# A change to a kernel

A Trainium2 kernel in raw Bass. Each change is traced through the code before it is run; then its result is given, and at the end why.

## The inputs

From the reference program:

~~~python
kernel_name = 'mk_gps_d2_gnn_r8_21a7ee'
~~~

The reference program's inputs, by name, type and shape:

~~~text
x: float32 [1250, 512]
src: int32 [20000]
dst: int32 [20000]
edge_attr_8: float32 [20000, 8]
L0_gnn_ln_g: float32 [512]
L0_gnn_ln_b: float32 [512]
L0_gnn_Wq: float32 [512, 512]
L0_gnn_bq: float32 [512]
L0_gnn_Wk: float32 [512, 512]
L0_gnn_bk: float32 [512]
L0_gnn_Wv: float32 [512, 512]
L0_gnn_bv: float32 [512]
L0_gnn_W1: float32 [512, 512]
L0_gnn_b1: float32 [512]
L0_gnn_W2: float32 [512, 512]
L0_gnn_b2: float32 [512]
L0_mix_Wqkv: float32 [1536, 512]
L0_mix_Wout: float32 [512, 512]
L0_mix_bout: float32 [512]
L0_ffn_Wg: float32 [512, 8]
L0_ffn_bg: float32 [8]
L0_ffn_W1: float32 [8, 512, 256]
L0_ffn_b1: float32 [8, 256]
L0_ffn_W2: float32 [8, 256, 512]
L0_ffn_b2: float32 [8, 512]
L1_gnn_W1l: float32 [512, 512]
L1_gnn_b1l: float32 [512]
L1_gnn_W1r: float32 [512, 512]
L1_gnn_W2l: float32 [512, 512]
L1_gnn_b2l: float32 [512]
L1_gnn_W2r: float32 [512, 512]
L1_gnn_ln1_w: float32 [512]
L1_gnn_ln1_b: float32 [512]
L1_gnn_ln2_w: float32 [512]
L1_gnn_ln2_b: float32 [512]
L1_mix_Wq: float32 [512, 512]
L1_mix_Wk: float32 [512, 512]
L1_mix_Wv: float32 [512, 512]
L1_mix_Wo: float32 [512, 512]
L1_mix_bo: float32 [512]
L1_mix_proj: float32 [266, 64]
L1_ffn_Wg: float32 [512, 16]
L1_ffn_bg: float32 [16]
L1_ffn_We: float32 [16, 512, 512]
L1_ffn_be: float32 [16, 512]
~~~

## The kernel

This version passes the check below. Parts that the changes do not touch are left out, as marked.

~~~python
from collections import namedtuple
from contextlib import ExitStack
import concourse.bass as bass
from concourse import mybir
import numpy as np
P = 128
N = 1250
D = 512
E = 20000
H = 8
HD = D // H
NT = 10
NP = NT * P
LAST = N - (NT - 1) * P
KC = D // P
# ... lines 16 to 23 left out
HI, LO = 80, 16
# ... lines 25 to 45 left out
def constants():
# ... lines 47 to 54 left out
    first = h % (P // LO) == 0
    c[:HI, 352:432] = (g[:, None] == g[None, :]) & (h[:, None] < h[None, :])
    c[:HI, 432:512] = g[:, None] == g[None, :]
    c[:HI, 512:592] = first[:, None] & (g[:, None] < g[None, :])
    c[:HI, 592:603] = first[:, None] & (g[:, None] < np.arange(11)[None, :])
# ... lines 60 to 66 left out
class Build:
# ... lines 68 to 71 left out
    def over(self, name, new, shape, dt=F32, words=0):
        return self.nc.alloc_sbuf_tensor_at(f"s{self.stage}_{new}", shape, dt, offset=self.where[name] + 4 * words)
    def tools(self, ctx, sems):
# ... lines 75 to 82 left out
        s = namedtuple("Semaphores", sems)(*[self.semaphore(f"{n}_{self.stage}") for n in sems.split()])
# ... lines 84 to 88 left out
    def semaphore(self, name):
        self.held.append(self.nc.alloc_semaphore(name))
        return self.held[-1]
# ... lines 92 to 104 left out
    def take(self):
        n, k = self.n, len(self.banks)
        self.n += 1
        if n >= k:
            self.pe.wait_ge(self.free, n - k + 1)
        return self.banks[n % k]
    def done(self, ins):
        ins.then_inc(self.full, 1)
# ... lines 113 to 115 left out
    def take(self):
        self.n += 1
        self.eng.wait_ge(self.full, self.n)
        return self.banks[(self.n - 1) % len(self.banks)]
    def done(self, ins):
        ins.then_inc(self.free, 1)
    def all_done(self):
        self.eng.wait_ge(self.free, self.n)
def product(nc, dst, lhs, rhs, first=True, last=True):
    for i, (x, y) in enumerate(zip(lhs, rhs)):
        ins = nc.tensor.matmul(dst, x, y, start=first and i == 0, stop=last and i == len(lhs) - 1)
    return ins
def product3(nc, dst, lh, ll, rh, rl):
    return product(nc, dst, lh + ll + lh, rh + rh + rl)
def tile(x, t):
    return [x[:, c, t * P:(t + 1) * P] for c in range(x.shape[1])]
def chunks(w, c0=0, cw=D):
    return [w[:, c, c0:c0 + cw] for c in range(w.shape[1])]
def transposes(nc, fill, rows, ident, t0, nt, c):
    dst = fill.take()
    for t in range(nt):
        last = nc.tensor.transpose(dst[:, t * P:(t + 1) * P], rows[:, t0 + t, c * P:(c + 1) * P], ident)
    fill.done(last)
# ... lines 139 to 186 left out
def bcast(v, parts=P):
    return v.rearrange("(a n) -> a n", a=1).broadcast_to([parts, v.shape[0]])
def prepare(b, top):
# ... lines 190 to 199 left out
    b.xnT = psb("xnT", [P, KC, NP])
# ... lines 201 to 216 left out
    with ExitStack() as ctx:
# ... lines 218 to 220 left out
        w_in = [b.semaphore(f"w_in{i}") for i in range(2)]
        kv_out = [b.semaphore(f"kv_out{i}") for i in range(4)]
# ... lines 223 to 242 left out
        before = sb("before", [EP, EP], BF16)
# ... lines 244 to 313 left out
        def _(act):
            n = [0]
            def take():
                n[0] += 1
                act.wait_ge(s.tp, n[0])
                return bank[(n[0] - 1) % 4]
# ... lines 320 to 338 left out
            for t0, nt in GRP:
                for c in range(KC):
# ... lines 341 to 343 left out
                    nc.scalar.activation(b.xnT[:, c, cols], src[:, 0:nt * P], ACT.Copy).then_inc(s.tp_free, 1)
        @block.vector
        def _(dve):
# ... lines 347 to 390 left out
            link(v.scalar_tensor_tensor(out=cum, in0=cum, scalar=off[:, 2:3], in1=hist, op0=ALU.add, op1=ALU.subtract))
# ... lines 392 to 394 left out
            v.tensor_tensor(base[1], by_tile, base[0], ALU.subtract).then_inc(s.based, 1)
# ... lines 396 to 458 left out
        def _(pe):
            n, m = [0], [0]
            def take():
                n[0] += 1
                if n[0] > 4:
                    pe.wait_ge(s.tp_free, n[0] - 4)
                return bank[(n[0] - 1) % 4]
            def fill():
# ... lines 467 to 495 left out
            def places(g):
                for t0, k in GROUPS[g]:
                    dst = fill()
# ... lines 499 to 511 left out
            for g in range(2, len(GROUPS)):
# ... lines 513 to 516 left out
                for i, t in fills_after(g):
                    if t < 0:
                        pe.wait_ge(w_in[i], 32)
                    dst = fill()
# ... lines 521 to 524 left out
def linear_attention(b, top):
    nc, a, cst = b.nc, b.a, b.cst
    ident = cst[:, 0:128]
    with ExitStack() as ctx:
        sb, ps, s = b.tools(ctx, "fa fa_free fd fd_free kmax kexp qsub qexp qn v_in krow qT_in ctx_in cv ca "
                                "dst_oh dst_ps dst_sb deg_out deg_in degmax q_in xh xl wh wl")
        w_in = [b.semaphore(f"mw_in{i}") for i in range(2)]
        sb("w_reg", [P, 2 * KC * D])
        w = [b.over("w_reg", f"w{i}", [P, KC, D], F32, i * KC * D) for i in range(2)]
        wl = [b.over("w_reg", f"wl{i}", [P, KC, D], F32R, i * KC * D) for i in range(2)]
# ... lines 535 to 548 left out
        xh, xl = b.over("qT", "xh", [P, KC, NP], F32R), b.over("xnT", "xl", [P, KC, NP], F32R)
# ... lines 550 to 568 left out
        def _(sp):
# ... lines 570 to 579 left out
            sp.wait_ge(s.fd, NT)
            sp.wait_ge(s.fa, 6 * KC + NT)
            sp.dma_start(b.q_rows[:, :, :], b.q_dram.rearrange("(t p) d -> p t d", p=P)).then_inc(s.q_in, 16)
            sp.wait_ge(s.fa, 9 * KC + NT)
# ... lines 584 to 595 left out
        def _(pe):
            na, nd = [0], [0]
            def fill_a():
                n = na[0]
                na[0] += 1
                if n >= 4:
                    pe.wait_ge(s.fa_free, n - 3)
# ... lines 603 to 611 left out
            def rows(dst, wi, t, sem):
                pe.wait_ge(s.wl, wi + 1)
                product3(nc, dst[:, :], tile(xh, t), tile(xl, t), chunks(wh[wi]), chunks(wl[wi])).then_inc(sem, 1)
            pe.wait_ge(b.wk_in, 16)
            for n, (c0, cw) in enumerate(CH):
                for m in range(KC):
                    dst = fill_a()
                    for c in range(KC):
                        last = nc.tensor.matmul(dst[:, 0:cw], wk[:, c, m * P:(m + 1) * P], b.xnT[:, c, c0:c0 + cw],
                                                start=(c == 0), stop=(c == KC - 1))
                    last.then_inc(s.fa, 1)
# ... lines 623 to 628 left out
            for t in range(NT):
                pe.wait_ge(s.xl, min(t // 4, 2) + 1)
                rows(fill_d(), 0, t, s.fd)
                rows(fill_a(), 1, t, s.fa)
            for m in range(KC):
                pe.wait_ge(s.kexp, m + 1)
                for t0, nt in GRP:
# ... lines 636 to 638 left out
                    last.then_inc(s.fa, 1)
            for t0, nt in GRP:
                pe.wait_ge(s.qn, t0 + nt)
                for m in range(KC):
# ... lines 643 to 645 left out
                    last.then_inc(s.fa, 1)
            pe.wait_ge(s.v_in, NT)
            pe.wait_ge(s.krow, 3 * KC)
            for m in range(KC):
# ... lines 650 to 653 left out
                last.then_inc(s.fd, 1)
            pe.wait_ge(s.qT_in, 3 * KC)
            for m in range(KC):
                pe.wait_ge(s.ctx_in, m + 1)
                for c0, cw in CH:
                    dst = fill_a()
                    nc.tensor.matmul(dst[:, 0:cw], cx[:, m, :], qT[:, m, c0:c0 + cw], start=True, stop=True).then_inc(s.fa, 1)
# ... lines 661 to 663 left out
        def _(act):
            n = [0]
            def empty(out, shape, sem):
                act.wait_ge(s.fa, n[0] + 1)
# ... lines 668 to 671 left out
                nc.scalar.activation(out, src, ACT.Copy).then_inc(s.fa_free, 1)
            link = chain(act, s.ca)
            for c0, cw in CH:
                nc.scalar.activation(xh[:, :, c0:c0 + cw], b.xnT[:, :, c0:c0 + cw], ACT.Copy).then_inc(s.xh, 1)
# ... lines 676 to 691 left out
            act.wait_ge(s.fa_free, n[0])
# ... lines 693 to 696 left out
            act.wait_ge(s.fa_free, n[0])
# ... lines 698 to 701 left out
            act.wait_ge(s.fa_free, n[0])
            act.sem_inc(s.qT_in, 3 * KC)
            for m in range(KC):
                for c0, cw in CH:
                    empty(b.xnT[:, m, c0:c0 + cw], cw, None)
            act.wait_ge(s.fa_free, n[0])
        @block.vector
        def _(dve):
# ... lines 710 to 725 left out
            def x_low(n):
                c0, cw = CH[n]
                dve.wait_ge(s.xh, n + 1)
                dve.wait_ge(s.fa, KC * (n + 1))
                nc.vector.tensor_tensor(xl[:, :, c0:c0 + cw], b.xnT[:, :, c0:c0 + cw], xh[:, :, c0:c0 + cw],
                                        ALU.subtract).then_inc(s.xl, 1)
            x_low(0)
            dve.wait_ge(s.dst_ps, 1)
            nc.vector.tensor_copy(deg_hl[:, :], bank[7][:3 * HB, 0:3 * LB]).then_inc(s.dst_sb, 1)
            for i in range(2):
                dve.wait_ge(s.wh, i + 1)
                nc.vector.tensor_tensor(wl[i][:, :, :], w[i][:, :, :], wh[i][:, :, :], ALU.subtract).then_inc(s.wl, 1)
            x_low(1)
            x_low(2)
            for m in range(KC):
                dve.wait_ge(s.fa_free, 2 * KC + m + 1)
# ... lines 742 to 750 left out
            for t in range(NT):
                dve.wait_ge(s.fd, t + 1)
                link(nc.vector.tensor_reduce(hm[:, t, 0, :], heads(bank[4 + t % 4][:, :]), AX.X, ALU.max))
                nc.vector.tensor_tensor(heads(q[:, t, :]), heads(bank[4 + t % 4][:, :]), each(hm[:, t, 0, :]),
                                        ALU.subtract).then_inc(s.qsub, 1)
# ... lines 756 to 762 left out
            for m in range(KC):
                dve.wait_ge(s.fd, NT + m + 1)
# ... lines 765 to 783 left out
def edge_scores(b, top):
# ... lines 785 to 792 left out
    b.last_stored = b.semaphore("last_stored")
# ... lines 794 to 802 left out
    b.w12_in = b.semaphore("w12_in")
    b.w1T, b.w2 = b.over("AT", "w1T", [P, KC, D], F32, KC * NP), b.over("AT", "w2", [P, KC, D], F32, KC * (NP - D))
    with ExitStack() as ctx:
        QUADS = -(-TILES // 4)
        sb, ps, s = b.tools(ctx, "identb ids idsT dist away ohT qe prod red wv_in vs vs_free v_sb")
        arrived = [b.semaphore(f"k_in{i}") for i in range(KB)]
# ... lines 809 to 814 left out
        v_out = [b.semaphore(f"v_out{i}") for i in range(2)]
# ... lines 816 to 937 left out
def edge_softmax(b, top):
# ... lines 939 to 944 left out
    b.v_arrived = [b.semaphore(f"v_in{i}") for i in range(VB)]
    with ExitStack() as ctx:
# ... lines 947 to 952 left out
        T = sb("T", [P, G, P])
# ... lines 954 to 975 left out
        def _(dve):
# ... lines 977 to 1023 left out
            def subtract(n):
                g0, g1 = third(n)
                dve.wait_ge(s.fin, n + 1)
                v.tensor_tensor(by_group(g0, g1), Wg[:, g0:g1, :, :].rearrange("p g h t -> p t (g h)"),
                                bank[3 + n][:, 0:(g1 - g0) * P].rearrange("p (x t) -> p t x", t=16), ALU.subtract).then_inc(s.less, 1)
            carry(0)
            carry(1)
            subtract(0)
            carry(2)
            subtract(1)
            subtract(2)
# ... lines 1035 to 1040 left out
        def _(pe):
# ... lines 1042 to 1054 left out
            def fold(m):
                dst = fw.take()
                lhs = chunks(b.w1T, m * P, P) if m < KC else [b1[:, c, :] for c in range(KC)]
                fw.done(product(nc, dst[:, :], lhs, chunks(b.w2)))
# ... lines 1059 to 1113 left out
def edge_sums(b, top):
    nc = b.nc
    with ExitStack() as ctx:
# ... lines 1117 to 1120 left out
        sb("parts", [P, 3 * KC * D])
        b.where_parts = b.where["parts"]
        part_of = lambda i, n, dt: b.over("parts", n, [P, KC, D], dt, i * KC * D)
# ... lines 1124 to 1158 left out
        def _(dve):
            link = chain(dve, s.cv)
            nc.vector.memset(zeros[:, :], 0.0).then_inc(s.zeroed, 1)
            def split(k, step):
# ... lines 1163 to 1167 left out
                elif step == 1:
                    ins = nc.vector.tensor_tensor(rest[:, :, :], w, w3[:, :, 0:H], ALU.subtract)
                elif step == 2:
                    ins = nc.vector.tensor_copy(w3[:, :, H:2 * H], rest[:, :, :])
                else:
                    ins = nc.vector.tensor_tensor(w3[:, :, 2 * H:3 * H], rest[:, :, :], w3[:, :, H:2 * H], ALU.subtract)
# ... lines 1174 to 1176 left out
            def low_part(n):
# ... lines 1178 to 1180 left out
                whole, high, low = ((b.w12, w12h, w12l), (wo, woh, wol))[i]
                nc.vector.tensor_tensor(low[:, c, :], whole[:, c, :], high[:, c, :], ALU.subtract)
# ... lines 1183 to 1268 left out
def attention_out(b, top):
# ... lines 1270 to 1278 left out
    b.wall_in = b.semaphore("wall_in")
    with ExitStack() as ctx:
        sb, ps, s = b.tools(ctx, "fa fa_free fd fd_free fv fv_half fv_free lg lg_free pf pf_free b_in listed routed g_in normed biased stats sd scaled xf cv cp "
# ... lines 1282 to 1288 left out
        b.wl = b.over("w12", "wl", [P, KC, D])
        wr_in = b.over("wr_in", "wr_rest", [P, 3, D])
        b.wr = [b.over("b12", "wr_first", [P, D])[:, :]] + [wr_in[:, i, :] for i in range(3)]
        bias, bout = b.over("wr_in", "bias", [P, 1, D]), b.over("b1", "bout", [P, D])
        mixh, mixl = b.over("wr_in", "mixh", [P, KC, P], F32R, D), b.over("xnT", "mixl", [P, KC, NP], F32R)
# ... lines 1294 to 1319 left out
        x_in = [b.semaphore(f"x_in{i}") for i in range(XB)]
        y_out = [b.semaphore(f"y_out{i}") for i in range(YB)]
        over = lambda name, shape, words: b.over("xnT", name, shape, F32, words)
# ... lines 1323 to 1331 left out
        vals, R0, mixT = b.vals, b.R0, b.xnT
# ... lines 1333 to 1336 left out
        def _(sp):
# ... lines 1338 to 1347 left out
            for t in range(NT):
                if t == NT - 1:
                    sp.wait_ge(s.fd, NT)
                    for e in range(EARLY, EXP0):
                        expert_in(sp, b, e)
                sp.wait_ge(s.xf, t + 1)
                sp.dma_start(b.x_rows[t * P:(t + 1) * P, :], vals[:, t, :]).then_inc(s.kept if t < 6 else s.stored, 16)
            for k in range(BLOCKS):
                sp.wait_ge(z.ysb, k + 1)
                sp.dma_start(y_slots[k * P:(k + 1) * P, :], y[k % YB][:, :]).then_inc(y_out[k % YB], 16)
                if k == 2:
                    sp.wait_ge(s.routed, 1)
                    sp.dma_start(b.wl[:, :, :], row_chunks(a["L1_gnn_W1lT"])).then_inc(z.wl_in, 16)
                    for c in range(KC):
                        sp.dma_start(b.wr[c], a["L1_gnn_W1rT"][c * P:(c + 1) * P, :]).then_inc(z.wl_in, 16)
# ... lines 1363 to 1366 left out
        def _(pool):
            link = chain(pool, s.cp)
            def mixed(t):
# ... lines 1370 to 1374 left out
                nc.gpsimd.tensor_tensor(mixl[:, :, t * P:(t + 1) * P], x, mixh[:, :, :], ALU.subtract).then_inc(s.mixl, 1)
# ... lines 1376 to 1395 left out
        def _(dve):
# ... lines 1397 to 1405 left out
            full = Emptier(dve, bank[3:5], s.fd, s.fd_free)
            turned_v = Emptier(dve, bank[0:2], s.fv_half, s.fv_free)
            def low(t):
                src = turned_v.take()
                if t >= 2:
                    dve.wait_ge(s.fd, t - 1)
                turned_v.done(v.tensor_tensor(vTl[t % 2][:, :, :], src[:, :].rearrange("p (c n) -> p c n", c=KC), vTh[t % 2][:, :, :],
                                              ALU.subtract))
            low(0)
            low(1)
# ... lines 1416 to 1465 left out
            for t in range(NT):
                if t + 2 < NT:
                    weigh(nc, b, t + 2).then_inc(s.normed, 1)
                if t:
                    norm.scales(dve, link, t - 1)
                    if t + 1 < NT:
                        low(t + 1)
# ... lines 1473 to 1491 left out
            nblk, upto, first = (per_e[:, k, :] for k in range(3))
# ... lines 1493 to 1496 left out
            link(v.tensor_tensor(first, upto, nblk, ALU.subtract))
            link(v.tensor_tensor(pick[:, :, :], two[:, :, :, :].rearrange("p t k e -> p (t k) e"), first.unsqueeze(1).broadcast_to([P, 2 * NT, EXP0]),
# ... lines 1499 to 1519 left out
            link(v.tensor_tensor(b.best[:, :, :], top8[:, :, 0:2], top8[:, :, 0:1].broadcast_to([P, NT, 2]), ALU.subtract))
            v.tensor_tensor(lgs[:, :, :], lgs[:, :, :], top8[:, :, 0:1].broadcast_to([P, NT, EXP0]), ALU.subtract).then_inc(s.shifted, 1)
# ... lines 1522 to 1552 left out
        def _(act):
            turned_v = Emptier(act, bank[0:2], s.fv, s.fv_half)
            full = Emptier(act, bank[2:3], s.fa, s.fa_free)
            def high(t):
                src = turned_v.take()
                if t >= 2:
                    act.wait_ge(s.fd, t - 1)
                turned_v.done(nc.scalar.activation(vTh[t % 2][:, :, :], src[:, :].rearrange("p (c n) -> p c n", c=KC), ACT.Copy))
            high(0)
            high(1)
            for t in range(NT + 1):
                if t:
                    norm.apply(act, vals[:, t - 1, :], R0[:, t - 1, :], t - 1).then_inc(s.xf, 1)
                    src = full.take()
                    full.done(nc.scalar.activation(mixT[:, :, (t - 1) * P:t * P], src[:, :].rearrange("p (c n) -> p c n", c=KC), ACT.Copy))
                if t + 2 < NT:
                    high(t + 2)
# ... lines 1570 to 1600 left out
        def _(pe):
            fv = Filler(pe, bank[0:2], s.fv, s.fv_free)
            fa = Filler(pe, bank[2:3], s.fa, s.fa_free)
            fd = Filler(pe, bank[3:5], s.fd, s.fd_free)
            def turn(fill, t):
                dst = fill.take()
                for c in range(KC):
                    last = nc.tensor.transpose(dst[:, c * P:(c + 1) * P], vals[:, t, c * P:(c + 1) * P], ident)
                fill.done(last)
            def logits(t):
                pe.wait_ge(s.fa_free, t + 1)
                if t >= 2:
                    pe.wait_ge(s.lg_free, t - 1)
                product(nc, lgb[t % 2][:, 0:EXP0], tile(mixT, t), chunks(wg, 0, EXP0)).then_inc(s.lg, 1)
# ... lines 1615 to 1624 left out
            for t in range(NT + 2):
# ... lines 1626 to 1631 left out
                if t < NT:
                    dst = fd.take()
                    pe.wait_ge(s.mixl, t + 1)
                    xh, xl = chunks(mixh, 0, P), tile(mixl, t)
                    product(nc, dst[:, :], xh + xl + xh, chunks(woh) * 2 + chunks(wol), last=False).then_inc(s.wo_used, 1)
                    pe.wait_ge(s.fv_free, t + 1)
                    xh, xl = chunks(vTh[t % 2], 0, P), chunks(vTl[t % 2], 0, P)
                    fd.done(product(nc, dst[:, :], xh + xl + xh, chunks(w12h) * 2 + chunks(w12l), first=False))
# ... lines 1640 to 1642 left out
                if 1 <= t <= NT:
                    pe.wait_ge(s.xf, t)
                    turn(fa, t - 1)
# ... lines 1646 to 1686 left out
                    pe.wait_ge(z.ysb, k - 1)
                for m in range(2):
                    last = nc.tensor.matmul(secb[k % 2][:, :], hT[k % 2][:, m, :],
                                            b.wall[:, bass.ds(of[k], 1), 2 * D + m * D:2 * D + (m + 1) * D].rearrange("p e n -> p (e n)"),
                                            start=(m == 0), stop=(m == 1))
                last.then_inc(z.sec, 1)
            turn_x(0)
            turn_x(1)
            pe.wait_ge(b.wall_in, 16 * (2 * EXP0 + 1))
            hidden(0)
            for k in range(BLOCKS):
                turn_h(k)
                if k + 1 < BLOCKS:
                    hidden(k + 1)
                if k + 2 < BLOCKS:
                    turn_x(k + 2)
                second(k)
            for r in regs:
                pe.free_register(r)
    b.route.close()
    b.fold.close()
def sage(b, top):
    nc, a, cst = b.nc, b.a, b.cst
    ident = cst[:, 0:128]
    with ExitStack() as ctx:
        sb, ps, s = b.tools(ctx, "fa fa_free fy fy_half fy_free fd fd_free stats sd scaled xn z_in hn hw hb h1 cv  "
                                "mid at_in w_in b_in lnv_in x3a wv_in wk_in whi wll wrl xf xlo x_out xh xl wvh wvl wkh wkl fv fv_free b2_in c24 cbt cbs b_hi b_st bb bbs acc")
        sb("w_reg", [P, 5 * D])
        wl, wr = b.wl, b.wr
        vec = sb("vec", [P, 3, D])
        h = sb("h", [P, NT, D])
        y_hi, y_lo = sb("y_hi", [P, NT, D], F32R), sb("y_lo", [P, NT, D], F32R)
        xhi = [sb(f"xhi{i}", [P, KC, P], F32R) for i in range(2)]
        xlo = [b.over("xnT", f"xlo{i}", [P, KC, P], F32R, (8 + i) * D) for i in range(2)]
        wlh, wrh = (b.over("xnT", n, [P, KC, D], F32R, k * KC * D) for k, n in enumerate(("wlh", "wrh")))
        wll = b.over("w_reg", "wll", [P, KC, D], F32R)
        wr_low = b.over("wr_in", "wr_low", [P, 3, D], F32R)
        wrl = [b.over("w_reg", "wrl_first", [P, D], F32R, KC * D)[:, :]] + [wr_low[:, i, :] for i in range(3)]
        xT_in = [b.semaphore(f"xT_in{i}") for i in range(len(CH))]
        xT_dram = nc.dram_tensor("xT_dram", (P, KC, NP), F32).ap()
        rdeg = sb("rdeg", [P, NT])
        norm = RowNorm(nc, sb, "n", s.stats, s.sd, s.scaled)
        bank = [ps(f"bank{i}", [P, D]) for i in range(8)]
        R0, xn, xnT, AT = b.R0, b.vals, b.xnT, b.AT
        GB = 4
        g_in = [b.semaphore(f"g_in{i}") for i in range(GB)]
        yg = [h[:, 6 + i, :] for i in range(GB)]
        E3 = 3 * EXP0
        b2 = b.over("y_lo", "b2", [E3, D], F32, 6 * D)
        combT = b.over("y_lo", "combT", [E3, NP], F32R, 7 * D)
        comb3 = b.over("y_lo", "comb3", [P, NT, E3], F32R, 7 * D + NP)
        b2_hi, b2_parts = b.over("y_hi", "b2_hi", [E3, D], F32R, 8 * D), b.over("y_hi", "b2_parts", [E3, D], F32R, 9 * D)
        third = sb("third", [E3, 1])
        T = [P, KC, NP]
        xh, xl = b.xh, b.xl = b.over("h", "xh", T, F32R), b.over("xnT", "xl", T, F32R)
# ... lines 1742 to 1747 stand in the diff
        LEFT = NT * (H * VW - D)
        wkl = b.wkl = b.over("y_lo", "wkl", [P, KC, D], F32R, LEFT)
        b.where_xh, b.where_v32 = b.where["h"], b.where["y_hi"]
        b.where_wkl, b.where_wkh = b.where["y_lo"] + 4 * LEFT, b.where["y_lo"] + 4 * (LEFT + H * M)
        wkh = b.wkh = b.over("y_lo", "wkh", [P, KC, D], F32R, LEFT + H * M)
        A32 = b.over("AT", "A32", [P, NT, NP])
        VEC = (("L1_gnn_b1l", "L1_gnn_ln1_w", "L1_gnn_ln1_b"), ("L1_gnn_b2l", "L1_gnn_ln2_w", "L1_gnn_ln2_b"))
        block = ctx.enter_context(nc.Block())
        @block.sync
        def _(sp):
            for i in range(3):
                sp.dma_start(b2[i * EXP0:(i + 1) * EXP0, :], a["L0_ffn_b2"]).then_inc(s.b2_in, 16)
            few = sp.value_load(b.few[0:1, 0:1], min_val=0, max_val=1)
            with sp.If(few == 0):
# ... lines 1762 to 1770 stand in the diff
                        sp.dma_start(wr[c], a["L1_gnn_W2rT"][c * P:(c + 1) * P, :]).then_inc(s.w_in, 16)
                else:
                    sp.wait_ge(s.acc, 4)
# ... lines 1774 to 1785 stand in the diff
            sp.dma_start(wk[:, :, :], row_chunks(a["L1_mix_Wk"])).then_inc(s.wk_in, 16)
        @block.tensor
        def _(pe):
            fa = Filler(pe, bank[:2], s.fa, s.fa_free)
            fy = Filler(pe, bank[2:4], s.fy, s.fy_free)
            fd = Filler(pe, bank[4:6], s.fd, s.fd_free)
            few = pe.value_load(b.few[0:1, 0:1], min_val=0, max_val=1)
            for n, (t0, nt) in enumerate(GRP):
                pe.wait_ge(s.c24, 3)
                if n == 2:
                    pe.wait_ge(s.cbs, 1)
                for t in range(nt):
                    last = nc.tensor.transpose(bank[6 + n % 2][:E3, t * P:(t + 1) * P], comb3[:, t0 + t, :].bitcast(F32), ident)
                last.then_inc(s.cbt, 1)
            pe.wait_ge(s.cbs, 3)
            pe.wait_ge(s.b_st, 1)
            def expert_bias(t):
                if t >= 2:
                    pe.wait_ge(s.bbs, t - 1)
                nc.tensor.matmul(bank[6 + t % 2][:, :], combT[:, t * P:(t + 1) * P], b2_parts[:, :], start=True, stop=True).then_inc(s.bb, 1)
            expert_bias(0)
            expert_bias(1)
            def turn(layer, t):
                pe.wait_ge((s.xn, s.h1)[layer], t + 1)
                dst = fa.take()
                for c in range(KC):
                    last = nc.tensor.transpose(dst[:, c * P:(c + 1) * P], (xn, h)[layer][:, t, c * P:(c + 1) * P], ident)
# ... lines 1813 to 1827 stand in the diff
                for yes, A, dt in ((1, AT, F32R), (0, A32, F32)):
                    fd.n, fa.n = n, m
                    with pe.If(few == yes):
                        if not yes:
                            pe.wait_ge(s.at_in, 16)
                        for t in range(NT):
                            dst = fd.take()
                            fd.done(product(nc, dst[:, :], [A[:, k, t * P:(t + 1) * P] for k in range(NT) for _ in range(2)],
                                            [y[:, k, :].bitcast(dt) for k in range(NT) for y in (y_hi, y_lo)]))
# ... lines 1837 to 1855 stand in the diff
            for t in range(NT):
                pe.wait_ge(s.xl, min(t // 4, len(CH) - 1) + 1)
                dst = fv.take()
                fv.done(product3(nc, dst[:, :], tile(xh, t), tile(xl, t), chunks(wvh), chunks(wvl)))
        @block.scalar
        def _(act):
            fa = Emptier(act, bank[:2], s.fa, s.fa_free)
# ... lines 1863 to 1873 stand in the diff
            def w_high(c):
                nc.scalar.activation(wlh[:, c, :] if c < KC else wrh[:, c - KC, :], wl[:, c, :] if c < KC else wr[c - KC], ACT.Copy
                                     ).then_inc(s.whi, 1)
# ... lines 1877 to 1887 stand in the diff
                    norm.apply(act, xn[:, t, :], R0[:, t, :], t).then_inc(s.xn, 1)
                    rows_in(t)
                if t >= 2:
                    y_high(t - 2)
            for layer, rows in ((0, h), (1, xn)):
                if layer:
                    for t in range(NT):
                        y_high(t)
# ... lines 1896 to 1902 stand in the diff
                    if t:
# ... lines 1904 to 1910 stand in the diff
                        h_in((t - 6) // 2)
                    if layer and t in (2, 3):
                        act.wait_ge(s.wv_in, 16)
                        for c in range(2 * t - 4, 2 * t - 2):
                            nc.scalar.activation(wvh[:, c, :], wv[:, c, :], ACT.Copy).then_inc(s.wvh, 1)
                    if layer and 4 <= t < 4 + len(CH):
                        act.wait_ge(xT_in[t - 4], 16)
                        c0, cw = CH[t - 4]
                        nc.scalar.activation(xh[:, :, c0:c0 + cw], xnT[:, :, c0:c0 + cw], ACT.Copy).then_inc(s.xh, 1)
            fv = Emptier(act, bank[6:8], s.fv, s.fv_free)
            for t in range(NT):
                src = fv.take()
                fv.done(nc.scalar.activation(v32[:, t, :, 0:HD], src[:, :].rearrange("p (h d) -> p h d", h=H), ACT.Copy))
                if t == 1:
                    act.wait_ge(s.wk_in, 16)
                if t in (1, 2):
                    for c in range(2 * t - 2, 2 * t):
                        nc.scalar.activation(wkh[:, c, :], wk[:, c, :], ACT.Copy).then_inc(s.wkh, 1)
        @block.vector
        def _(dve):
            v = nc.vector
            link = chain(dve, s.cv)
            fy = Emptier(dve, bank[2:4], s.fy_half, s.fy_free)
            fd = Emptier(dve, bank[4:6], s.fd, s.fd_free)
            v.tensor_copy(comb3[:, :, 0:EXP0], b.comb[:, :, :]).then_inc(s.c24, 1)
            dve.wait_ge(s.c24, 1)
            v.tensor_tensor(comb3[:, :, EXP0:2 * EXP0], b.comb[:, :, :], comb3[:, :, 0:EXP0], ALU.subtract).then_inc(s.c24, 1)
            v.tensor_copy(comb3[:, :, 2 * EXP0:E3], comb3[:, :, 0:EXP0]).then_inc(s.c24, 1)
# ... lines 1939 to 1947 stand in the diff
                    dve.wait_ge(s.fd, 2 * NT + t - 1)
                v.tensor_tensor(xlo[t % 2][:, :, :], xf[:, :, :], xhi[t % 2][:, :, :], ALU.subtract).then_inc(s.xlo, 1)
            def y_low_and_z(layer, t):
                src = fy.take()
                fy.done(v.tensor_tensor(y_lo[:, t, :], src[:, :], y_hi[:, t, :], ALU.subtract))
                if t == 0:
                    dve.wait_ge(s.b_in, 16 * (layer + 1))
                src = fd.take()
                fd.done(v.tensor_tensor((h, xn)[layer][:, t, :], src[:, :], vec[:, 0, :], ALU.add))
                dve.wait_ge(s.fd_free, fd.n)
                dve.sem_inc(s.z_in, 1)
            def expert_sums(t):
                for k in range(2):
                    n = 2 * t + k
                    dve.wait_ge(g_in[n % GB], 16 * (n // GB + 1))
                    if k:
                        dve.wait_ge(s.acc, n)
                    v.scalar_tensor_tensor(out=R0[:, t, :], in0=yg[n % GB], scalar=b.best[:, t, k:k + 1], in1=R0[:, t, :],
                                           op0=ALU.mult, op1=ALU.add).then_inc(s.acc, 1)
                dve.wait_ge(s.acc, 2 * t + 2)
                dve.wait_ge(s.bb, t + 1)
                v.tensor_tensor(R0[:, t, :], R0[:, t, :], bank[6 + t % 2][:, :], ALU.add).then_inc(s.bbs, 1)
                dve.wait_ge(s.bbs, t + 1)
# ... lines 1971 to 1976 stand in the diff
                    y_low_and_z(0, t - 2)
            for layer, out in ((0, h), (1, xn)):
                if layer:
                    for t in range(NT):
                        if t:
                            y_low_and_z(1, t)
                        if 1 <= t and t + 2 < NT:
                            h_low(t + 2)
                dve.wait_ge(s.lnv_in, 32 * (layer + 1))
                for t in range(NT + 3):
                    if t < NT:
                        src = fd.take()
                        fd.done(v.scalar_tensor_tensor(out=out[:, t, :], in0=src[:, :], scalar=rdeg[:, t:t + 1], in1=out[:, t, :],
                                                       op0=ALU.mult, op1=ALU.add))
                        fd.all_done()
                        norm.stats(dve, link, out[:, t, :], NT * (layer + 1) + t)
                    if 1 <= t <= NT:
                        norm.scales(dve, link, NT * (layer + 1) + t - 1)
                    if layer and 5 <= t < 5 + len(CH):
                        c0, cw = CH[t - 5]
                        dve.wait_ge(s.xh, t - 4)
                        v.tensor_tensor(xl[:, :, c0:c0 + cw], xnT[:, :, c0:c0 + cw], xh[:, :, c0:c0 + cw], ALU.subtract).then_inc(s.xl, 1)
                    if layer and t in (3, 4):
                        for c in range(2 * t - 6, 2 * t - 4):
                            dve.wait_ge(s.wvh, c + 1)
                            v.tensor_tensor(wvl[:, c, :], wv[:, c, :], wvh[:, c, :], ALU.subtract).then_inc(s.wvl, 1)
                    if 2 <= t <= NT + 1:
                        dve.wait_ge(s.hn, layer * NT + t - 1)
                        v.tensor_tensor(out[:, t - 2, :], out[:, t - 2, :], vec[:, 1, :], ALU.mult).then_inc(s.hw, 1)
                    if t == NT + 2 and layer == 0:
                        h_low(2)
                        y_low_and_z(1, 0)
                    if t >= 3 and layer == 0:
                        dve.wait_ge(s.hb, t - 2)
                        v.scalar_tensor_tensor(out=h[:, t - 3, :], in0=h[:, t - 3, :], scalar=0.0, in1=xn[:, t - 3, :],
                                               op0=ALU.max, op1=ALU.add).then_inc(s.h1, 1)
                    if layer == 0 and t in (7, 9):
                        h_low((t - 7) // 2)
            for c in range(KC):
                dve.wait_ge(s.wkh, c + 1)
# ... lines 2017 to 2030 stand in the diff
                    nc.gpsimd.tensor_tensor(wrl[c - KC], wr[c - KC], wrh[:, c - KC, :], ALU.subtract).then_inc(s.wrl, 1)
            def biased(layer, t):
                pool.wait_ge(s.hw, layer * NT + t + 1)
                out = (h, xn)[layer][:, t, :]
                nc.gpsimd.tensor_tensor(out, out, vec[:, 2, :], ALU.add).then_inc(s.hb, 1)
            pool.wait_ge(s.lnv_in, 32)
            for t in range(NT):
                biased(0, t)
                if 2 <= t < 2 + KC:
                    w_low(2 * t - 4)
                    w_low(2 * t - 3)
            for t in range(NT):
                pool.wait_ge(s.h1, t + 1)
                nc.gpsimd.tensor_tensor(R0[:, t, :], R0[:, t, :], h[:, t, :], ALU.add).then_inc(s.mid, 1)
            pool.wait_ge(s.lnv_in, 64)
            for t in range(NT + 1):
                if t < NT:
                    biased(1, t)
                if t:
                    pool.wait_ge(s.hb, NT + t)
                    pool.wait_ge(s.mid, t)
                    nc.gpsimd.tensor_tensor(R0[:, t - 1, :], R0[:, t - 1, :], xn[:, t - 1, :], ALU.add).then_inc(s.x3a, 1)
def performer(b, top):
    nc, a, cst = b.nc, b.a, b.cst
    ident = cst[:, 0:128]
    EPS = 1e-4
    NORM = float(HD) ** -0.25
    VW = HD + 1
    with ExitStack() as ctx:
        sb, ps, s = b.tools(ctx, "w_in whs wls wos p_in p_zero ones_in bo biased cv "
                                "fs fs_free fk fk_free sqs sq_used dg_free qin "
                                "km km_act km_dve kept gm gx gx_free kbias ek ekb ctx_in ct ct_free kb_ps kb_in "
                                "dq dq_free kmx qbias rden scaled tq tq_free used oq_half oq_free fo fo_free o_in scr "
                                "g_in stats sd normed xf added tr tr_half tr_free sums mean lgp idx sc ex gate gp weh wel be_in fe fe_free y out_s")
        T = [P, KC, NP]
        kf = b.over("AT", "kf", T, F32)
        wst = b.over("AT", "wst", [P, KC, D], F32, KC * NP)
        sb("E0", [P, H * M])
        sb("sq_reg", [P, 4 * M])
        pj = sb("pj", [P, 2, M])
        sb("gap", [P, 8 * D - (H + 6) * M - 4])
        sb("xh_reg", [P, KC * NP])
        sb("v_reg", [P, NT * H * VW])
        xh, xl, v32 = b.xh, b.xl, b.v32
        assert b.where["xh_reg"] == b.where_xh and b.where["v_reg"] == b.where_v32
        qp = [b.over("vals", f"qp{i}", [P, 3, D], F32, i * 3 * D) for i in range(2)]
        cx = b.over("v_reg", "cx", [P, 36, HD])
        heads_of = lambda x, cw, i: x[:cw, 12 * i:12 * i + 12, :].rearrange("p (q b) d -> p q b d", b=3)[:, :, 0:3:2, :]
        placed = lambda x, cw, i, h: x[:cw, 12 * i + 3 * (h // 2) + h % 2:12 * i + 3 * (h // 2) + h % 2 + 2, :].rearrange("p b d -> p (b d)")
        sb("E1", [P, H * M])
        cT, ks = sb("cT", [P, H, M]), sb("ks", [P, H, M])
        assert b.where["E1"] == b.where_wkl and b.where["cT"] == b.where_wkh
        WH = [b.wkh, b.over("E0", "WqH", [P, KC, D], F32R), b.over("E1", "WoH", [P, KC, D], F32R)]
        WL = [b.wkl, b.over("E1", "WqL", [P, KC, D], F32R), b.over("cT", "WoL", [P, KC, D], F32R)]
        sq = [b.over("sq_reg", f"sq{i}", [P, D], F32, i * D) for i in range(2)]
        eq = [b.over("E0", "ef0", [P, 4, M]), b.over("E0", "ef1", [P, 4, M], F32, 4 * M), b.over("sq_reg", "ef2", [P, 4, M])]
# ... lines 2087 to 2092 left out
        we_in = [b.semaphore(f"we_in{c}") for c in range(KC)]
        wg, bg, be = sb("wg", [P, KC, EXP1]), sb("bg", [1, EXP1]), sb("be", [P, D])
# ... lines 2095 to 2107 left out
        xf = b.over("AT", "xf", [P, NT, D])
        fh, fl = b.over("AT", "fh", T, F32R, KC * NP), b.over("xnT", "fl", T, F32R)
# ... lines 2110 to 2148 left out
        def _(pool):
            g = nc.gpsimd
            g.memset(pj[:, :, :], 0.0).then_inc(s.p_zero, 1)
            def split(i):
# ... lines 2153 to 2155 left out
                g.tensor_tensor(WL[i + 1][:, :, :], wst[:, :, :], WH[i + 1][:, :, :], ALU.subtract).then_inc(s.wls, 1)
# ... lines 2157 to 2159 left out
            def piece(c):
                if c < KC:
                    g.tensor_copy(WH[2][:, c, :], wst[:, c, :]).then_inc(s.wos, 1)
                else:
                    pool.wait_ge(s.wos, c - KC + 1)
                    last = g.tensor_tensor(WL[2][:, c - KC, :], wst[:, c - KC, :], WH[2][:, c - KC, :], ALU.subtract)
# ... lines 2166 to 2179 left out
            pool.wait_ge(s.xf, 2)
            g.tensor_tensor(acc[:, :], xf[:, 0, :], xf[:, 1, :], ALU.add).then_inc(s.added, 1)
            for t in range(2, NT - 1):
                pool.wait_ge(s.xf, t + 1)
                pool.wait_ge(s.added, t - 1)
                g.tensor_tensor(acc[:, :], acc[:, :], xf[:, t, :], ALU.add).then_inc(s.added, 1)
# ... lines 2186 to 2192 left out
        def _(pe):
            fs = Filler(pe, bank[0:4], s.fs, s.fs_free)
            dg = Filler(pe, bank[7:8], s.sq_used, s.dg_free)
            def transposed(i, x, nsq):
# ... lines 2197 to 2207 left out
                for k in range(KC * len(CH)):
                    m, (c0, cw) = k // len(CH), CH[k % len(CH)]
                    dst = fs.take()
                    fs.done(product3(nc, dst[:, 0:cw], chunks(WH[i], m * P, P), chunks(WL[i], m * P, P),
                                     chunks(xh, c0, cw), chunks(xl, c0, cw)))
# ... lines 2213 to 2298 left out
            for t in range(NT + 2):
                if t < NT:
                    dst = fo.take()
                    fo.done(product3(nc, dst[:, :], tile(xh, t), tile(xl, t), chunks(WH[2]), chunks(WL[2])))
                if t == NT + 1:
                    pe.wait_ge(s.xf, NT)
                    for c in range(KC):
                        last = nc.tensor.matmul(sums[:, c, 0:1], xf[:LAST, NT - 1, c * P:(c + 1) * P], ones[:LAST, 0:1], start=True, stop=True)
# ... lines 2307 to 2310 left out
                if t >= 2:
                    pe.wait_ge(s.xf, t - 1)
                    dst = tr.take()
                    for c in range(KC):
                        last = nc.tensor.transpose(dst[:, c * P:(c + 1) * P], xf[:, t - 2, c * P:(c + 1) * P], ident)
# ... lines 2316 to 2318 left out
            product(nc, bank[6][0:1, 0:EXP1], [mean[:, c:c + 1] for c in range(KC)], chunks(wg, 0, EXP1)).then_inc(s.lgp, 1)
# ... lines 2320 to 2338 left out
        def _(act):
# ... lines 2340 to 2380 left out
            for k in range(len(GH) + 3):
# ... lines 2382 to 2389 left out
                if k >= 3:
                    t0, nt, h = GH[k - 3]
                    if h % 2:
                        act.wait_ge(s.used, 2 * NT + k - 2)
                        f(xh[:, h // 2, t0 * P:(t0 + nt) * P], bank[6 + ((k - 3) // 2) % 2][:, 0:nt * P], ACT.Copy).then_inc(s.oq_half, 1)
# ... lines 2395 to 2402 left out
            for t in range(NT + 3):
                if t < NT:
                    norm.root(act, t)
                if 1 <= t <= NT:
                    norm.apply(act, xf[:, t - 1, :], R0[:, t - 1, :], t - 1).then_inc(s.xf, 1)
# ... lines 2408 to 2417 left out
        def _(dve):
# ... lines 2419 to 2450 left out
            v.tensor_scalar(kb[:, :, :], diag[:, 0, :, :], -1.0, g1[:, 1:2], ALU.mult, ALU.subtract).then_inc(s.kbias, 1)
# ... lines 2452 to 2462 left out
            for k in range(len(GH) + 3):
# ... lines 2464 to 2474 left out
                if k < len(GH):
                    t0, nt, h = GH[k]
                    for t in range(t0, t0 + nt):
# ... lines 2478 to 2481 left out
                        v.tensor_tensor(qb[:, t, h:h + 1], qmax[:, t, h:h + 1], diag[:, 1, t, h:h + 1], ALU.subtract).then_inc(s.qbias, 1)
                if k >= 3:
                    t0, nt, h = GH[k - 3]
                    if h % 2:
                        src = oq.take()
                        cols = slice(t0 * P, (t0 + nt) * P)
                        oq.done(v.tensor_tensor(xl[:, h // 2, cols], src[:, 0:nt * P], xh[:, h // 2, cols], ALU.subtract))
            fo = Emptier(dve, bank[0:4], s.fo, s.fo_free)
            tr = Emptier(dve, turned, s.tr_half, s.tr_free)
            def low():
                src = tr.take()
                cols = slice((tr.n - 1) * P, tr.n * P)
                tr.done(v.tensor_tensor(fl[:, :, cols], src[:, :].rearrange("p (c n) -> p c n", c=KC), fh[:, :, cols], ALU.subtract))
            for t in range(NT):
# ... lines 2496 to 2502 left out
                if 3 <= t < NT - 1:
                    low()
            norm.scales(dve, link, NT - 1)
            low()
            low()
# ... lines 2508 to 2510 left out
            low()
# ... lines 2512 to 2515 left out
            v.tensor_scalar(sc[:, 1, :], sc[:, 0, :], mx8[:, 0:1], None, ALU.subtract).then_inc(s.sc, 1)
            low()
# ... lines 2518 to 2522 left out
            for c in range(KC):
                dve.wait_ge(s.weh, c + 1)
                v.tensor_tensor(wel[:, c, :], wes[:, c, :], weh[:, c, :], ALU.subtract).then_inc(s.wel, 1)
# ... lines 2526 to 2567 left out
~~~

## The check

Each version is built for the chip and then run in the instruction-level simulator with its race detector on. The run must end, and the outputs must be finite and agree with the reference within bounds. A version can fail by a data race, a semaphore race, a deadlock, NaN or inf, wrong values, a read of memory that it has not written, or a refusal by the build. The simulator fills memory that was never written with NaN and refuses most reads of bytes that still belong to an earlier tile. The race detector takes semaphore waits and drains, with what follows from them, as order. Queue order serves between TensorE's matmuls and transposes, except in the row-tile case below; on another engine it does not order a compute instruction's write after an earlier compute instruction's read, whatever the distance. It also counts as data races, when nothing orders them, two engines on one PSUM bank and 32-partition quadrant, reads included; two matmuls from different row tiles of one tiling mode into one bank and quadrant; and two Pool instructions in which different Q7 cores both read or both write the same 16 partitions, the cores being counted from each operand's start partition. A wait on an engine's compute instruction covers its earlier compute instructions. Most reads of SBUF or PSUM bytes last written under another tensor's name are refused, padding included.

## Change 1, to the kernel above

~~~diff
--- before.py
+++ after.py
@@ -1742,6 +1742,7 @@
         wv, wvl = b.over("w_reg", "wv", [P, KC, D]), b.over("w_reg", "wvl", [P, KC, D], F32R)
         wvh = sb("wvh", [P, KC, D], F32R)
         xf = b.over("wvh", "xf", [P, KC, P])
+        xw = [b.over("vec", f"xw{i}", [P, KC, P], F32, (1 + i) * D) for i in range(2)]
         wk = b.over("AT", "wk", [P, KC, D], F32, 2 * KC * NP)
         VW = HD + 1
         v32 = b.v32 = b.over("y_hi", "v32", [P, NT, H, VW])
@@ -1762,9 +1763,6 @@
                 sp.dma_start(A32[:, :, :], b.AT_dram).then_inc(s.at_in, 16)
             for i in range(2):
                 if i:
-                    for t in range(NT):
-                        sp.wait_ge(s.fa_free, t + 1)
-                        sp.dma_start(xT_dram[:, :, t * P:(t + 1) * P], xnT[:, :, t * P:(t + 1) * P]).then_inc(s.x_out, 16)
                     sp.wait_ge(s.z_in, NT)
                     sp.dma_start(wl[:, :, :], row_chunks(a["L1_gnn_W2lT"])).then_inc(s.w_in, 16)
                     for c in range(KC):
@@ -1774,12 +1772,17 @@
                 sp.dma_start(vec[:, 0, :], bcast(a[VEC[i][0]])).then_inc(s.b_in, 16)
                 if i:
                     sp.wait_ge(s.h1, NT)
+                else:
+                    for t in range(NT):
+                        sp.wait_ge(s.xf, t + 1)
+                        sp.dma_start(xT_dram[:, :, t * P:(t + 1) * P], xw[t % 2][:, :, :]).then_inc(s.x_out, 16)
+                    sp.wait_ge(s.x_out, 16 * NT)
+                    sp.wait_ge(s.xlo, NT)
                 for j in (1, 2):
                     sp.dma_start(vec[:, j, :], bcast(a[VEC[i][j]])).then_inc(s.lnv_in, 16)
             sp.wait_ge(s.fd, 3 * NT)
             sp.dma_start(wv[:, :, :], row_chunks(a["L1_mix_Wv"])).then_inc(s.wv_in, 16)
-            sp.wait_ge(s.x_out, 16 * NT)
-            sp.wait_ge(s.xlo, NT)
+            sp.wait_ge(s.xlo, 2 * NT)
             for i, (c0, cw) in enumerate(CH):
                 sp.dma_start(xnT[:, :, c0:c0 + cw], xT_dram[:, :, c0:c0 + cw]).then_inc(xT_in[i], 16)
             sp.wait_ge(s.fd, 4 * NT)
@@ -1813,15 +1816,15 @@
                 fa.done(last)
                 if layer == 0 and t + 2 < NT:
                     expert_bias(t + 2)
-            def whole(fill, t, w):
-                pe.wait_ge(s.fa_free, t + 1)
+            def parts(layer, fill, t, high, low, low_sem):
+                pe.wait_ge(s.fa_free, NT * layer + t + 1)
                 dst = fill.take()
-                fill.done(product(nc, dst[:, :], tile(xnT, t), w))
-            def parts(fill, t, high, low):
-                pe.wait_ge(s.fa_free, NT + t + 1)
-                pe.wait_ge(s.xlo, t + 1)
-                dst = fill.take()
-                fill.done(product3(nc, dst[:, :], chunks(xhi[t % 2], 0, P), chunks(xlo[t % 2], 0, P), high, low))
+                xh, xl = chunks(xhi[t % 2], 0, P), chunks(xlo[t % 2], 0, P)
+                product(nc, dst[:, :], xh, high, last=False)
+                pe.wait_ge(s.xlo, NT * layer + t + 1)
+                product(nc, dst[:, :], xl, high, first=False, last=False)
+                pe.wait_ge(low_sem, KC * (layer + 1))
+                fill.done(product(nc, dst[:, :], xh, low, first=False))
             def aggregate(layer):
                 pe.wait_ge(s.fy_free, NT * (layer + 1))
                 n, m = fd.n, fa.n
@@ -1837,19 +1840,19 @@
                             if layer == 0 and t in (5, 6):
                                 turn(1, t - 5)
             turn(0, 0)
+            pe.wait_ge(s.whi, 2 * KC)
             for t in range(NT):
-                whole(fy, t, chunks(wl))
+                parts(0, fy, t, chunks(wlh), chunks(wll), s.wll)
                 if t + 1 < NT:
                     turn(0, t + 1)
-                whole(fd, t, wr)
+                parts(0, fd, t, chunks(wrh), wrl, s.wrl)
             aggregate(0)
-            pe.wait_ge(s.wll, KC)
+            pe.wait_ge(s.whi, 4 * KC)
             for t in range(NT):
                 if t and t + 1 < NT:
                     turn(1, t + 1)
-                parts(fy, t, chunks(wlh), chunks(wll))
-                pe.wait_ge(s.wrl, KC)
-                parts(fd, t, chunks(wrh), wrl)
+                parts(1, fy, t, chunks(wlh), chunks(wll), s.wll)
+                parts(1, fd, t, chunks(wrh), wrl, s.wrl)
             aggregate(1)
             fv = Filler(pe, bank[6:8], s.fv, s.fv_free)
             pe.wait_ge(s.wvl, KC)
@@ -1863,11 +1866,17 @@
             fy = Emptier(act, bank[2:4], s.fy, s.fy_half)
             def rows_in(t):
                 src = fa.take()
-                fa.done(nc.scalar.activation(xnT[:, :, t * P:(t + 1) * P], src[:, :].rearrange("p (c n) -> p c n", c=KC), ACT.Copy))
+                if t >= 2:
+                    act.wait_ge(s.xlo, t - 1)
+                    act.wait_ge(s.x_out, 16 * (t - 1))
+                nc.scalar.activation(xw[t % 2][:, :, :], src[:, :].rearrange("p (c n) -> p c n", c=KC), ACT.Copy).then_inc(s.xf, 1)
+                if t >= 2:
+                    act.wait_ge(s.fd, t - 1)
+                fa.done(nc.scalar.activation(xhi[t % 2][:, :, :], src[:, :].rearrange("p (c n) -> p c n", c=KC), ACT.Copy))
             def h_in(t):
                 src = fa.take()
                 if t:
-                    act.wait_ge(s.xlo, t)
+                    act.wait_ge(s.xlo, NT + t)
                 nc.scalar.activation(xf[:, :, :], src[:, :].rearrange("p (c n) -> p c n", c=KC), ACT.Copy).then_inc(s.xf, 1)
                 act.wait_ge(s.fd, 2 * NT + t - 1 if t >= 2 else NT)
                 fa.done(nc.scalar.activation(xhi[t % 2][:, :, :], src[:, :].rearrange("p (c n) -> p c n", c=KC), ACT.Copy))
@@ -1877,11 +1886,15 @@
             def y_high(t):
                 src = fy.take()
                 fy.done(nc.scalar.activation(y_hi[:, t, :], src[:, :], ACT.Copy))
+            for c in range(KC):
+                w_high(c)
             act.wait_ge(s.b2_in, 48)
             nc.scalar.activation(b2_hi[:, :], b2[:, :], ACT.Copy).then_inc(s.b_hi, 1)
             for n, (t0, nt) in enumerate(GRP):
                 act.wait_ge(s.cbt, n + 1)
                 nc.scalar.activation(combT[:, t0 * P:(t0 + nt) * P], bank[6 + n % 2][:E3, 0:nt * P], ACT.Copy).then_inc(s.cbs, 1)
+            for c in range(KC, 2 * KC):
+                w_high(c)
             for t in range(NT + 2):
                 if t < NT:
                     norm.root(act, t)
@@ -1896,7 +1909,7 @@
                         if t + 2 < NT:
                             h_in(t + 2)
                     act.wait_ge(s.mid, NT)
-                    act.wait_ge(s.xlo, NT)
+                    act.wait_ge(s.xlo, 2 * NT)
                 for t in range(NT + 1):
                     if t < NT:
                         norm.root(act, NT * (layer + 1) + t)
@@ -1904,7 +1917,6 @@
                         norm.apply(act, rows[:, t - 1, :], rows[:, t - 1, :], NT * (layer + 1) + t - 1).then_inc(s.hn, 1)
                     if layer == 0 and 2 <= t < 2 + KC:
                         act.wait_ge(s.w_in, 16 * (KC + 1))
-                        act.wait_ge(s.x_out, 16 * NT)
                         w_high(2 * t - 4)
                         w_high(2 * t - 3)
                     if layer == 0 and t in (6, 8):
@@ -1939,9 +1951,17 @@
             link(v.tensor_scalar(third[:, :], cst[:E3, 603:604], 2.0 * EXP0, -1.0, ALU.is_ge, ALU.mult))
             link(v.tensor_scalar(rdeg[:, :], b.deg[:, :], 1.0, None, ALU.max))
             link(v.reciprocal(rdeg[:, :], rdeg[:, :]))
+            for c in range(KC):
+                dve.wait_ge(s.whi, c + 1)
+                v.tensor_tensor(wll[:, c, :], wl[:, c, :], wlh[:, c, :], ALU.subtract).then_inc(s.wll, 1)
             dve.wait_ge(s.b_hi, 1)
             v.scalar_tensor_tensor(out=b2_parts[:, :], in0=b2_hi[:, :], scalar=third[:, 0:1], in1=b2[:, :], op0=ALU.mult,
                                    op1=ALU.add).then_inc(s.b_st, 1)
+            def x_low(t):
+                dve.wait_ge(s.fa_free, t + 1)
+                if t >= 2:
+                    dve.wait_ge(s.fd, t - 1)
+                v.tensor_tensor(xlo[t % 2][:, :, :], xw[t % 2][:, :, :], xhi[t % 2][:, :, :], ALU.subtract).then_inc(s.xlo, 1)
             def h_low(t):
                 dve.wait_ge(s.fa_free, NT + t + 1)
                 if t >= 2:
@@ -1971,6 +1991,9 @@
             for t in range(NT + 2):
                 if t < NT:
                     expert_sums(t)
+                if 1 <= t <= NT:
+                    x_low(t - 1)
+                if t < NT:
                     norm.stats(dve, link, R0[:, t, :], t)
                     norm.scales(dve, link, t)
                 if t >= 2:
@@ -2017,14 +2040,22 @@
                 v.tensor_tensor(wkl[:, c, :], wk[:, c, :], wkh[:, c, :], ALU.subtract).then_inc(s.wkl, 1)
         @block.gpsimd
         def _(pool):
+            def right_low(c):
+                pool.wait_ge(s.whi, KC + c + 1)
+                nc.gpsimd.tensor_tensor(wrl[c], wr[c], wrh[:, c, :], ALU.subtract).then_inc(s.wrl, 1)
             for n in range(2 * NT):
                 if n >= GB:
                     pool.wait_ge(s.acc, n - GB + 1)
                 nc.gpsimd.indirect_dma_start(out=yg[n % GB], out_offset=None, in_=b.y_slots,
                                              in_offset=bass.IndirectOffsetOnAxis(ap=b.pos[:, n // 2, n % 2:n % 2 + 1], axis=0)
                                              ).then_inc(g_in[n % GB], 16)
+                if n == GB - 1:
+                    right_low(0)
+                    right_low(1)
+                if n in (GB, GB + 1):
+                    right_low(n - GB + 2)
             def w_low(c):
-                pool.wait_ge(s.whi, c + 1)
+                pool.wait_ge(s.whi, 2 * KC + c + 1)
                 if c < KC:
                     nc.gpsimd.tensor_tensor(wll[:, c, :], wl[:, c, :], wlh[:, c, :], ALU.subtract).then_inc(s.wll, 1)
                 else:
~~~

### Trace

**Step 1. The hunks in order.**
- 1742: `xw[0]`, `xw[1]` laid over `vec` at words D and 2D, [P, KC, P] each.
- SP, layer 1: the stores of `xnT` to `xT_dram` go. SP, layer 0: ten stores from `xw[t % 2]` on `s.x_out`, gated by `s.xf`, then waits on `x_out` 160 and `xlo` 10, before `vec[:, 1:3]` is loaded. Later, `xlo` 2*NT.
- PE: `whole` goes. `parts` serves both layers, with waits on `fa_free`, `xlo`, `wll` and `wrl`; new waits on `whi` 8 and 16.
- ACT: `rows_in` writes `xw` (`s.xf`) and `xhi` (`fa_free`), with waits on `xlo`, `x_out` and `fd`. `h_in` offsets `xlo` by NT. Eight `w_high` calls come early; the `x_out` wait before the layer 1 `w_high` goes.
- DVE: an early `wll` loop and `x_low(t)`.
- Pool: `right_low(0..3)` among the gathers; `w_low` offset by 2*KC.

**Step 2. Does `xw` fit in `vec`?** `vec` is 3*D words. `xw[0]` takes words 512 to 1023 and `xw[1]` takes 1024 to 1535. The bias in `vec[:, 0, :]` takes 0 to 511. No byte is shared with the bias. The load of rows 1 and 2 follows `sp.wait_ge(s.x_out, 16 * NT)` and `sp.wait_ge(s.xlo, NT)`. All ten stores and all ten DVE reads are over by then, and the readers of `vec[:, 1]` and `vec[:, 2]` wait on `lnv_in`.

**Step 3. `xnT` regions in layer 0.** `wlh` is words 0 to 2047, `wrh` 2048 to 4095, and `xlo[0..1]` 4096 to 5119, which fills KC*NP = 5120. Layer 0 no longer writes `xnT` as rows. Nothing collides there.

**Step 4. Low weights.** `wrl[1..3]` sit on `wr_in` at word 0, the bytes of `wr[1..3]`. `right_low(c)` reads `wr[c]` and overwrites the same row in place. Has ACT finished with `wr[c]`? `pool.wait_ge(s.whi, KC + c + 1)` says so. Each row is read under the DMA's name before it changes name. The reload for layer 1 waits on `z_in` 10, which comes after `fd_free` 10, so PE has finished `wrl`, `wrh`, `wll` and `wlh`. `w_reg` words 0 to 2559 are now written early; part of the preceding stage's end is in left-out lines.

**Step 5. Can the start deadlock?** ACT gives `whi` 1 to 4 first, then `b_hi`. DVE does four `wll` pieces, then `b_st`. PE gives `cbt`, ACT gives `cbs` and then `whi` 5 to 8. PE runs `expert_bias(0)`, `expert_bias(1)` and `turn(0, 0)`, then passes `whi` 8.
- At DVE t=1, `expert_sums(1)` needs `bb` 2, which is given. `x_low(0)` then needs `fa_free` 1, from `rows_in(0)`.
- PE `parts(0, fy, 0)` needs `xlo` 1 and `wll` 4, and `turn(0, 1)` follows. `parts(0, fd, 0)` needs `wrl` 4.
- Pool reaches `right_low(3)` after gather 5, which needs `acc` 2. DVE gives that in `expert_sums(0)`.

**Step 6. A middle trip.** At DVE t=2, `x_low(1)` comes before `y_low_and_z(0, 0)`. The latter needs `y_high(0)`, which ACT issues after `rows_in(2)`. `rows_in(2)` needs `turn(0, 2)`, which follows `parts(0, fy, 1)`, which needs `xlo` 2, already given. Its `fd` 1 comes from `parts(0, fd, 0)`. The cycle does not close. On the last trip `x_low(9)` runs at t=10 after `fa_free` 10. `rows_in(9)` waits on `xlo` 8 and `fd` 8, both reachable.

**Step 7. Ring reuse of `xhi` and `xlo`.** `rows_in(t)` and `x_low(t)` wait on `fd` t-1. PE completion there covers both products of row t-2, since the `fy` group is issued before the `fd` group of that row. In layer 1, `h_in(0)` waits on `fd` NT, and `NT + t` on `xlo` protects `xf`. The offsets agree with ten increments per layer.

**Step 8. Ring reuse of `xw` against the stores.** The writer on ACT is `nc.scalar.activation(xw[t % 2]...)`, and the DMA reads the same tile. The guard is `act.wait_ge(s.x_out, 16 * (t - 1))`. For t=2 the value is 16, meant to say that store 0 has finished with `xw[0]`. Which stores can be in flight by then? ACT has already run `rows_in(0)` and `rows_in(1)`, so `s.xf` is 2 before the wait is reached. SP needs only `sp.wait_ge(s.xf, t + 1)`: at t=1 that is `xf` 2, and nothing makes SP wait for store 0. Stores 0 and 1 are then both outstanding, and both post to `s.x_out`.

**Step 9. Does the queue order them?** Both go out on SP. The Trainium skill's DMA page ("HWDGE ordering" and the section on increments of 16) states that completion is not FIFO per issuing engine, and that two DMAs in flight on one semaphore let a later one's increments fill the count. So `x_out >= 16` can be met by store 1, or by a mixture, with store 0 still reading `xw[0]`. ACT would then overwrite `xw[0]` with row tile 2. The same holds at t=3 with 32, where store 2 can fill in for store 1, and on to t=9 with 128 while store 8 may be out.

**Step 10. Does another wait repair it?** `s.xlo` t-1 concerns DVE's read, and `fd` t-1 concerns PE. Neither depends on a store. SP's total wait of 160 comes after all ten stores, too late for the ring. The other rings shown use one semaphore per slot (`g_in[n % GB]`, `y_out[k % YB]`), whereas `s.x_out` is single. The old use of it was only for the total of 160, where no ambiguity exists.

**Step 11. Remaining places.** `s.xf` is also raised by `h_in`, but SP's waits reach only 10, which the first ten ACT increments supply in order. `s.lnv_in` and `s.b_in` are waited on as totals of what has been issued. The F32R outputs are written as rounded values by ACT, DVE and Pool, and the split product has the form already used. Pool touches SBUF only.

**Step 12. Weighing.** The fault met first is the wait on `s.x_out` at `rows_in(2)`, which different DMAs' increments can meet. Its consequence would be an unordered write to `xw[0]` against store 0's read, a data race resting on the same defect. The ambiguous wait is the root, so the forecast is a semaphore race, with the data race as second choice.

Verdict before the run: it fails with a semaphore race (chance of passing: 6 in 100).

### Result

The version failed with a semaphore race.

~~~text
SemaphoreRace: Activation (I-22999) waits for semaphore $134 x_out_15 >= 16, which can be met by SP (I-21107) (incremented it to 16) and also by SP (I-21109) (incremented it to 32): on hardware the wait may pass after either.
~~~

## Trying a fix

Steps 8 to 10 found this fault. Activation's `x_out_15 >= 16` is `rows_in(2)`'s wait for store 0; SP's I-21107 and I-21109 are stores 0 and 1, outstanding together on one semaphore. Each `xw` slot needs its own count, as `g_in` gives its buffers.

~~~diff
--- before.py
+++ after.py
@@ -1711,5 +1711,5 @@
     with ExitStack() as ctx:
         sb, ps, s = b.tools(ctx, "fa fa_free fy fy_half fy_free fd fd_free stats sd scaled xn z_in hn hw hb h1 cv  "
-                                "mid at_in w_in b_in lnv_in x3a wv_in wk_in whi wll wrl xf xlo x_out xh xl wvh wvl wkh wkl fv fv_free b2_in c24 cbt cbs b_hi b_st bb bbs acc")
+                                "mid at_in w_in b_in lnv_in x3a wv_in wk_in whi wll wrl xf xlo xh xl wvh wvl wkh wkl fv fv_free b2_in c24 cbt cbs b_hi b_st bb bbs acc")
         sb("w_reg", [P, 5 * D])
         wl, wr = b.wl, b.wr
@@ -1744,4 +1744,5 @@
         xf = b.over("wvh", "xf", [P, KC, P])
         xw = [b.over("vec", f"xw{i}", [P, KC, P], F32, (1 + i) * D) for i in range(2)]
+        xw_out = [b.semaphore(f"xw_out{i}") for i in range(2)]
         wk = b.over("AT", "wk", [P, KC, D], F32, 2 * KC * NP)
         VW = HD + 1
@@ -1776,6 +1777,7 @@
                     for t in range(NT):
                         sp.wait_ge(s.xf, t + 1)
-                        sp.dma_start(xT_dram[:, :, t * P:(t + 1) * P], xw[t % 2][:, :, :]).then_inc(s.x_out, 16)
-                    sp.wait_ge(s.x_out, 16 * NT)
+                        sp.dma_start(xT_dram[:, :, t * P:(t + 1) * P], xw[t % 2][:, :, :]).then_inc(xw_out[t % 2], 16)
+                    for i_out in range(2):
+                        sp.wait_ge(xw_out[i_out], 16 * (NT // 2))
                     sp.wait_ge(s.xlo, NT)
                 for j in (1, 2):
@@ -1869,5 +1871,5 @@
                 if t >= 2:
                     act.wait_ge(s.xlo, t - 1)
-                    act.wait_ge(s.x_out, 16 * (t - 1))
+                    act.wait_ge(xw_out[t % 2], 16 * (t // 2))
                 nc.scalar.activation(xw[t % 2][:, :, :], src[:, :].rearrange("p (c n) -> p c n", c=KC), ACT.Copy).then_inc(s.xf, 1)
                 if t >= 2:
~~~

Before `rows_in(t)` rewrites a slot it waits for that slot's t // 2 earlier stores. Store t follows that write through `s.xf`, so one slot never has two stores out. Both slots end at 80, which the two SP waits require before `vec` is reloaded. One semaphore more is held. The waits on `xlo`, `fd`, `wll` and `wrl` recount without a cycle; a second fault hidden behind the first remains the main risk. Chance of passing: 84 in 100.

The patched version passed the check.

The pass confirms that the check finds neither a race nor a deadlock once each `xw` slot counts its own stores; the patched version was not run on a chip. The patch cures the fault and gives up no part of the change: `rows_in(t)` waits for the slot it rewrites, while the other slot's store may still be out. The early splits and `right_low` passed with it, but no run tested those hunks alone.

## Why change 1 failed

The rule that decides the case is that an increment which a wait does not count must be ordered after that wait, or after the increments that the wait counts; store 1's increment of `x_out` was ordered after neither. The message reports that, and the Trainium skill's DMA page gives the hardware side, as step 9 tells. Before the change `x_out` was waited on only for the full 160, which all ten stores must supply.

A chip would be exposed too: ACT could overwrite `xw[0]` while store 0 still reads it, putting wrong rows in `xT_dram` (not run). Of the two cases in step 9 it is the mixture that does this: within one ring store 1's increment follows store 0's read, but a store's packets may be spread over several engines, and one engine may have posted for both stores while another still reads for store 0.

The trace in hindsight. Steps 8 and 9 decided it, and step 10 rightly showed that no other wait covers the stores.

The patched version keeps the `vec` overlay, the `xhi` and `xlo` ring, the early weight splits and Pool's `right_low` calls, so its pass settles for the check the deadlock and overlap doubts of steps 2 to 7. Step 4 left the end of the preceding stage's use of `w_reg` to left-out lines. The second fault ranked in step 12, the data race on `xw[0]`, has the same root, and the patched version does not have it.

To carry over. When a store through a two-slot ring replaces stores that were waited on only as a total, count how many DMAs can be in flight on the semaphore at each partial wait. If the next slot's store can be issued before that wait passes, and nothing orders its increments after those that the wait counts, the wait can be met by the wrong store; a semaphore for each slot removes this.
